# A change to a kernel

A Trainium2 kernel in Tile for eight cores. Each change is traced through the code before it is run; then its result is given, and at the end why.

## The inputs

From the reference program:

~~~python
kernel_name = 'mk_xattn_ffn_d1_seqx_r8_fc8fdf'
~~~

The reference program's inputs, by name, type and shape, before any split over the cores:

~~~text
x: bfloat16 [16, 64, 256]
ctx_2048: bfloat16 [16, 64, 256]
L0_xattn_w_in: bfloat16 [192, 64]
L0_xattn_b_in: bfloat16 [192]
L0_xattn_w_out: bfloat16 [64, 64]
L0_xattn_b_out: bfloat16 [64]
L0_xattn_w_ct: bfloat16 [64, 64]
L0_xattn_b_ct: bfloat16 [64]
L0_ffn_gate_w: bfloat16 [8, 256]
L0_ffn_w1: bfloat16 [8, 128, 256]
L0_ffn_w2: bfloat16 [8, 256, 128]
L0_ffn_w3: bfloat16 [8, 128, 256]
L0_ffn_ws1: bfloat16 [128, 256]
L0_ffn_ws2: bfloat16 [256, 128]
L0_ffn_ws3: bfloat16 [128, 256]
~~~

## The kernel

This version passes the check below.

~~~python
from concourse import mybir
from concourse.masks import make_identity
F32 = mybir.dt.float32
BF16 = mybir.dt.bfloat16
U32 = mybir.dt.uint32
ALU = mybir.AluOpType
ACTF = mybir.ActivationFunctionType
AX = mybir.AxisListType
ET = mybir.EngineType
LIMIT = 64.0 / 8.0**0.5
def input_shard_spec():
    b = (("core_a", "core_b", "hbm"), None, None)
    return {"x": b, "ctx_2048": b}
def kernel(tc, ins, outs):
    nc = tc.nc
    ins = {k: v[tuple(slice(None) for _ in v.shape)] for k, v in ins.items()}
    out = outs[0][:, :, :]
    with (
        tc.sbuf_pool(name="sb", bufs=1) as sb,
        tc.psum_pool(name="ps", bufs=1) as ps,
        tc.manual_schedule(engines={ET.PE, ET.DVE, ET.Activation, ET.Pool, ET.SP}),
    ):
        _body(tc, nc, ins, out, sb, ps)
def _body(tc, nc, ins, out, sb, ps):
    x = ins["x"].rearrange("b e t -> (b e) t")
    ctx = ins["ctx_2048"].rearrange("b e t -> (b e) t")
    w_in, b_in = ins["L0_xattn_w_in"], ins["L0_xattn_b_in"]
    w_out, b_out = ins["L0_xattn_w_out"], ins["L0_xattn_b_out"]
    w_ct, b_ct = ins["L0_xattn_w_ct"], ins["L0_xattn_b_ct"]
    gate_w = ins["L0_ffn_gate_w"]
    w1, w2, w3 = ins["L0_ffn_w1"], ins["L0_ffn_w2"], ins["L0_ffn_w3"]
    ws1, ws2, ws3 = ins["L0_ffn_ws1"], ins["L0_ffn_ws2"], ins["L0_ffn_ws3"]
    V, S, G, T, Y = nc.vector, nc.scalar, nc.gpsimd, nc.tensor, nc.sync
    def st(shape, dt, name):
        return sb.tile(shape, dt, name=name, tag=name)
    def pS(name, dt=F32):
        return ps.tile([128, 2, 512 if dt == F32 else 1024], dt, name=name, tag="S", bufs=3)
    def pO(c, name, dt=F32):
        return ps.tile([128, 512 if dt == F32 else 1024], dt, name=name, tag=f"o{c}", bufs=1)
    x_sb = st([128, 256], BF16, "x_sb")
    wq = st([128, 2, 64], BF16, "wq")
    wv = st([128, 2, 64], BF16, "wv")
    brow = st([128, 5, 2, 64], BF16, "brow")
    bd4s = st([128, 544], BF16, "bd4s")
    bd4 = bd4s[:, 0:512].rearrange("p (j f) -> p j f", j=4)
    def diag(t, u):
        return t[:].rearrange("p (j f) -> p j f", f=136)[:, :, 64 * u : 64 * u + 64].rearrange(
            "p j (h r) -> p j h r", r=32)[:, :, :, 0:8]
    bd = st([128, 5, 128], BF16, "bd")
    bc = st([128, 3, 1], BF16, "bc")
    bv = bc[:, 2, :]
    gw = st([8, 256], BF16, "gw")
    ctx_sb = st([128, 256], BF16, "ctx_sb")
    w1T = st([128, 2, 1152], BF16, "w1T")
    w3T = st([128, 2, 1152], BF16, "w3T")
    w2T = st([128, 1, 2304], BF16, "w2T")
    S.dma_start(out=wv[0:64, :, :], in_=w_in[128:192, :].unsqueeze(1).to_broadcast([64, 2, 64]))
    S.dma_start(out=wv[64:128, :, :], in_=w_out.unsqueeze(1).to_broadcast([64, 2, 64]))
    S.preload_act_table_set("natural_log_exp_and_others")
    Y.dma_start(out=x_sb[:], in_=x)
    Y.dma_start(out=wq[:], in_=w_in[0:128, :].unsqueeze(1).to_broadcast([128, 2, 64]))
    ones = st([128, 256], BF16, "ones")
    V.memset(ones[:], 1.0)
    V.memset(bd4s[:], 0.0)
    for d in range(2):
        Y.dma_start(out=bc[64 * d : 64 * d + 64, :, :], in_=b_in.rearrange("(a e o) -> e a o", a=3, o=1))
    ident = st([128, 128], BF16, "ident")
    make_identity(nc, ident[:])
    def brow_dma(a, na, src):
        Y.dma_start(out=brow[0:1, a : a + na, :, :],
                    in_=src.rearrange("(o a u e) -> o a u e", o=1, a=na, u=1).to_broadcast([1, na, 2, 64]))
    V.memset(bd[:], 0.0)
    eps = st([128, 1], F32, "eps")
    V.memset(eps[:], 1e-5)
    brow_dma(3, 1, b_out)
    Y.dma_start(out=gw[:], in_=gate_w)
    Y.dma_start(out=ctx_sb[:], in_=ctx)
    for d in range(2):
        Y.dma_start(out=bd[64 * d : 64 * d + 64, 4, 64 * d : 64 * d + 64], in_=w_ct)
    brow_dma(4, 1, b_ct)
    Y.dma_start_transpose(out=w1T[:, :, 0:128], in_=ws1)
    Y.dma_start_transpose(out=w3T[:, :, 0:128], in_=ws3)
    Y.dma_start_transpose(out=w1T[:, :, 128:1152], in_=w1.rearrange("e i d -> (e i) d"))
    Y.dma_start_transpose(out=w3T[:, :, 128:1152], in_=w3.rearrange("e i d -> (e i) d"))
    Y.dma_start_transpose(out=w2T[:, :, 0:256], in_=ws2)
    Y.dma_start_transpose(out=w2T[:, :, 256:2304], in_=w2.rearrange("e d i -> (e d) i"))
    mside = st([128, 64], BF16, "mside")
    mmain = st([128, 128], BF16, "mmain")
    vp = st([128, 2, 4, 4, 32], BF16, "vp")
    vs = st([128, 2, 4, 4, 32], BF16, "vs")
    onesp = st([128, 4, 32], BF16, "onesp")
    oness = st([128, 2, 4, 32], BF16, "oness")
    jmask = st([128, 4], F32, "jmask")
    bqm = st([128, 4], F32, "bqm")
    V.tensor_reduce(out=jmask[:], in_=ident[:].rearrange("p (g j d) -> p j g d", g=4, j=4), axis=AX.XY, op=ALU.add)
    G.tensor_tensor(out=bqm[:], in0=jmask[:], in1=bc[:, 0, :].to_broadcast([128, 4]), op=ALU.mult)
    G.affine_select(out=mmain[:], in_=ones[:, 0:128], pattern=[[1, 128]], compare_op=ALU.is_ge,
                    fill=0.0, base=64, channel_multiplier=-1)
    G.affine_select(out=mmain[:], in_=mmain[:], pattern=[[-1, 128]], compare_op=ALU.is_ge,
                    fill=0.0, base=64, channel_multiplier=1)
    G.affine_select(out=mside[0:64, :], in_=ones[0:64, 0:64], pattern=[[1, 64]], compare_op=ALU.is_ge,
                    fill=0.0, base=0, channel_multiplier=-1)
    G.affine_select(out=mside[64:128, :], in_=ones[64:128, 0:64], pattern=[[-1, 64]], compare_op=ALU.is_ge,
                    fill=0.0, base=0, channel_multiplier=1)
    G.memset(vs[:], 0.0)
    iota8 = st([128, 8], F32, "iota8")
    G.iota(iota8[:], pattern=[[1, 8]], base=0, channel_multiplier=0, allow_small_or_imprecise_dtypes=True)
    V.memset(onesp[:], 0.0)
    V.memset(oness[:], 0.0)
    for j in range(4):
        V.memset(onesp[:, j, 8 * j : 8 * j + 8], 1.0)
    for a in range(2):
        V.tensor_copy(out=oness[64 * a : 64 * a + 64, a], in_=onesp[64 * a : 64 * a + 64])
    stats1 = st([128, 6], F32, "stats1")
    mv1 = st([128, 2], F32, "mv1")
    stats2 = st([128, 2, 6], F32, "stats2")
    mv2 = st([128, 2], F32, "mv2")
    def ln_rstd(mv, n):
        lv = st([128, 1], F32, "lv" + n)
        rstd = st([128, 1], F32, "rstd" + n)
        S.activation(out=lv[:], in_=mv[:, 1:2], func=ACTF.Ln, bias=eps[:])
        S.activation(out=rstd[:], in_=lv[:], func=ACTF.Exp, scale=-0.5)
        return rstd
    def ln_apply(src, dst, mv, rstd):
        V.tensor_scalar(out=dst, in0=src, scalar1=mv[:, 0:1], scalar2=rstd[:], op0=ALU.subtract, op1=ALU.mult)
    dup = lambda t: t[:].rearrange("p a e -> p (a e)")
    warm = pS("warm")
    def dummy(t, k, n=128):
        for _ in range(k):
            T.matmul(t[:, 0, 0:n], ones[:, 0:128], ones[:, 0:n], start=True, stop=True)
    tp = pO(1, "tp", BF16)
    dummy(warm, 10, 256)
    tp2 = pO(0, "tp2", BF16)
    T.transpose(tp[:, 0:128], dup(wq), ident[:])
    T.transpose(tp2[:, 0:128], dup(wv), ident[:])
    dummy(warm, 3, 256)
    V.bn_stats(out=stats1[:], in_=x_sb[:])
    V.bn_aggr(out=mv1[:], in_=stats1[:])
    tq = tp[:, 0:128].rearrange("p (a e) -> p a e", a=2)
    tq2 = tp2[:, 0:128].rearrange("p (a e) -> p a e", a=2)
    rstd1 = ln_rstd(mv1, "1")
    hb = [slice(0, 64), slice(64, 128)]
    for d in range(2):
        V.tensor_copy(out=bd[hb[d], 0:2, hb[d]], in_=tq[hb[d]])
    for d in range(2):
        S.copy(out=bd[hb[d], 2:4, hb[d]], in_=tq2[hb[d]])
    xn = st([128, 256], BF16, "xn")
    ln_apply(x_sb[:], xn[:], mv1, rstd1)
    for d in range(2):
        V.tensor_copy(out=diag(bd4s, d)[hb[d]], in_=tq[hb[d], 0, :].rearrange("p (h j d) -> p j h d", h=2, j=4))
    b2 = brow[:].rearrange("p a b e -> p a (b e)")
    kq = pO(1, "kq")
    qo = [pS(f"qx{j}")[:, 0, 0:256] for j in range(3)] + [pO(0, "qx3")[:, 0:256]]
    T.matmul(kq[:, 0:256], bd[:, 1, :], xn[:], start=True, stop=True)
    for j in range(4):
        T.matmul(qo[j], bd4[:, j, :], xn[:], start=True, stop=True)
    V.memset(vp[:], 0.0)
    kT = st([128, 256], BF16, "kT")
    qm = st([128, 4, 256], BF16, "qm")
    gwT = st([128, 2, 2, 8], BF16, "gwT")
    V.tensor_copy(out=kT[:], in_=kq[:, 0:256])
    def q_act(j):
        S.activation(out=qm[:, j, :], in_=qo[j], func=ACTF.Identity, bias=bqm[:, j : j + 1])
    def q_dve(j):
        V.tensor_scalar_add(out=qm[:, j, :], in0=qo[j], scalar1=bqm[:, j : j + 1])
    q_act(0)
    q_dve(1)
    q_act(2)
    q_dve(3)
    SC = 1.0 / (8.0 ** 0.5)
    lnD = st([128, 256], F32, "lnD")
    rD = st([128, 256], F32, "rD")
    on = st([128, 256], BF16, "on")
    yT = st([128, 256], BF16, "yT")
    x2 = st([128, 256], F32, "x2")
    nb = st([128, 1], F32, "nb")
    bcol = st([128, 1], F32, "bcol")
    bctx = st([128, 256], BF16, "bctx")
    x2p = {}
    def x2_0(c):
        cs = slice(128 * c, 128 * c + 128)
        T.matmul(x2p[c], b2[0:1, 4, :], ones[0:1, 0:128], start=True, stop=False, skip_group_check=True)
        T.matmul(x2p[c], ident[:], x_sb[:, cs], start=False, stop=False, skip_group_check=True)
        T.matmul(x2p[c], bd[:, 4, :], bctx[:, cs], start=False, stop=False, skip_group_check=True)
    def x2_1(c):
        cs = slice(128 * c, 128 * c + 128)
        T.matmul(x2p[c], bd[:, 4, :], yT[:, cs], start=False, stop=True, skip_group_check=True)
    babs = st([128, 1], F32, "babs")
    def attention(n):
        od = {}
        started = set()
        def od_of(c):
            if c not in od:
                od[c] = pO(c, f"od{c}{n}")
            return od[c][:, 0:256].rearrange("p (a q) -> p a q", a=2)
        def pv_mm(c, g, dst, lhs, rhs, qs, last):
            first = (c, g) not in started
            started.add((c, g))
            T.matmul(od_of(c)[32 * g : 32 * g + 32, dst, qs], lhs, rhs, start=first, stop=last, skip_group_check=True)
        def s_mm(out, r, j, ks, qs):
            T.matmul(out, kT[r, ks], qm[r, j, qs], start=True, stop=True)
        def s_main(c, jp):
            ss = [pS(f"s{c}{jp}{pr}{n}") for pr in range(2)]
            cs = slice(128 * c, 128 * c + 128)
            for jj in range(2):
                for g in range(4):
                    s_mm(ss[g // 2][:, g % 2, 128 * jj : 128 * jj + 128], slice(32 * g, 32 * g + 32), 2 * jp + jj, cs, cs)
            return ss
        def s_side():
            ss = [pS(f"ss{pr}{n}") for pr in range(2)]
            for j in range(4):
                for g in range(4):
                    r = slice(32 * g, 32 * g + 32)
                    o_ = ss[g // 2][:, g % 2, 64 * j : 64 * j + 64]
                    s_mm(o_[0:64], r, j, slice(128, 192), slice(64, 128))
                    s_mm(o_[64:128], r, j, slice(64, 128), slice(128, 192))
            return ss
        def e(ss, mask, w, nm_):
            pms = []
            for pr in range(2):
                src = ss[pr][:, :, 0:256]
                p0 = st([128, 2, 256], BF16, f"p0{nm_}{pr}")
                pm = st([128, 2, 256], BF16, f"pm{nm_}{pr}")
                S.activation(out=p0[:], in_=src, func=ACTF.Exp, scale=SC)
                V.tensor_tensor(out=pm[:].rearrange("p g (j f) -> p (g j) f", f=w),
                                in0=p0[:].rearrange("p g (j f) -> p (g j) f", f=w),
                                in1=mask[:].unsqueeze(1).to_broadcast([128, 512 // w, w]), op=ALU.mult)
                pms.append(pm)
            return pms
        def v_main(pms, c, jp):
            for jj in range(2):
                j = 2 * jp + jj
                for dst in (1, 0):
                    for g in range(4):
                        pv_mm(c, g, dst, vp[:, c, g, j, :] if dst == 0 else onesp[:, j, :],
                              pms[g // 2][:, g % 2, 128 * jj : 128 * jj + 128], slice(0, 128),
                              j == 3 and dst == 0)
        def v_side(pms, a):
                for j in range(4):
                    for dst in (1, 0):
                        for g in range(4):
                            pv_mm(a, g, dst, vs[:, a, g, j, :] if dst == 0 else oness[:, a, j, :],
                                  pms[g // 2][:, g % 2, 64 * j : 64 * j + 64], slice(64 - 64 * a, 128 - 64 * a),
                                  False)
        def norm_a(c):
            cs = slice(128 * c, 128 * c + 128)
            S.activation(out=lnD[:, cs], in_=od_of(c)[:, 1], func=ACTF.Ln)
            S.activation(out=rD[:, cs], in_=lnD[:, cs], func=ACTF.Exp, scale=-1.0)
        def norm_b(c):
            cs = slice(128 * c, 128 * c + 128)
            V.tensor_tensor(out=on[:, cs], in0=od_of(c)[:, 0], in1=rD[:, cs], op=ALU.mult)
        po = {}
        def proj_a(c):
            cs = slice(128 * c, 128 * c + 128)
            T.matmul(po[c][:, 0, 0:128], bd[:, 3, :], on[:, cs], start=True, stop=True)
        def proj_b(c):
            cs = slice(128 * c, 128 * c + 128)
            V.scalar_tensor_tensor(out=yT[:, cs], in0=po[c][:, 0, 0:128], scalar=nb[:], in1=ctx_sb[:, cs],
                                   op0=ALU.max, op1=ALU.mult)
        def proj_c(c):
            V.bn_stats(out=stats2[:, c, :], in_=x2p[c])
            S.copy(out=x2[:, 128 * c : 128 * c + 128], in_=x2p[c])
        qkmax = st([128, 2], F32, "qkmax")
        s0 = s_main(0, 0)
        V.tensor_reduce(out=qkmax[:, 0:1], in_=kT[:], axis=AX.X, op=ALU.max, apply_absolute_value=True)
        s1 = s_side()
        pv = pO(0, "pv")
        for c in range(2):
            cs = slice(128 * c, 128 * c + 128)
            T.matmul(pv[:, cs], xn[:, cs], bd[:, 2, :], start=True, stop=True)
        T.matmul(pv[:, 256:257], bd[:, 3, :], bv, start=True, stop=False)
        T.matmul(pv[:, 256:257], b2[0:1, 3, :], ones[0:1, 0:1], start=False, stop=True)
        vpf = vp[:].rearrange("p c g j f -> p (c g) (j f)")
        vsrc = pv[:, 0:256].rearrange("p (cg j d) -> p cg j d", cg=8, j=4)
        for j in range(4):
            V.tensor_copy(out=vpf[:, :, 40 * j : 40 * j + 8], in_=vsrc[:, :, j, :])
        V.tensor_scalar_mul(out=nb[:], in0=pv[:, 256:257], scalar1=-1.0)
        G.tensor_copy(out=vs[0:64, 0], in_=vp[0:64, 1])
        G.tensor_copy(out=vs[64:128, 1], in_=vp[64:128, 0])
        G.tensor_scalar(out=bcol[:], in0=nb[:], scalar1=-1.0, scalar2=None, op0=ALU.mult)
        G.tensor_scalar(out=bctx[:], in0=ctx_sb[:], scalar1=bcol[:], scalar2=None, op0=ALU.mult)
        gp = pO(0, "gp", BF16)
        for c in range(2):
            T.transpose(gp[:, 8 * c : 8 * c + 8], gw[:, 128 * c : 128 * c + 128], ident[0:8, 0:8])
        p0 = e(s0, mmain, 128, "a")
        gpv = gp[:, 0:16].rearrange("p (c e) -> p c e", c=2)
        V.tensor_copy(out=gwT[:, :, 0, :], in_=gpv)
        V.tensor_scalar_mul(out=gwT[:, :, 1, :], in0=gpv, scalar1=-0.5)
        p1 = e(s1, mside, 64, "c")
        s2 = s_main(0, 1)
        v_main(p0, 0, 0)
        p2 = e(s2, mmain, 128, "b")
        s3 = s_main(1, 0)
        qu = pO(1, "qu")
        T.matmul(qu[:, 0:256], bd[:, 0, :], xn[:], start=True, stop=True)
        v_side(p1, 0)
        p3 = e(s3, mmain, 128, "d")
        s4 = s_main(1, 1)
        V.tensor_reduce(out=babs[:], in_=bc[:, 0, :], axis=AX.X, op=ALU.max, apply_absolute_value=True)
        V.tensor_reduce(out=qkmax[:, 1:2], in_=qu[:, 0:256], axis=AX.X, op=ALU.max, apply_absolute_value=True)
        v_side(p1, 1)
        v_main(p2, 0, 1)
        p4 = e(s4, mmain, 128, "e")
        norm_a(0)
        v_main(p3, 1, 0)
        norm_b(0)
        v_main(p4, 1, 1)
        for c in range(2):
            x2p[c] = od[c][:, 256:384]
            po[c] = pS(f"po{c}{n}")
        wm = pS("wm")
        dummy(wm, 2)
        proj_a(0)
        norm_a(1)
        x2_0(0)
        proj_b(0)
        dummy(wm, 4)
        x2_1(0)
        norm_b(1)
        dummy(wm, 3)
        proj_a(1)
        x2_0(1)
        proj_b(1)
        proj_c(0)
        dummy(wm, 4)
        x2_1(1)
        proj_c(1)
        dummy(wm, 12)
        return qkmax
    qkmax = attention("")
    prod = st([128, 1], F32, "prod")
    pmax = st([1, 1], F32, "pmax")
    flag = st([1, 1], mybir.dt.int32, "flag")
    G.tensor_tensor(out=babs[:], in0=babs[:], in1=qkmax[:, 1:2], op=ALU.add)
    G.tensor_tensor(out=prod[:], in0=qkmax[:, 0:1], in1=babs[:], op=ALU.mult)
    G.tensor_reduce(out=pmax[:], in_=prod[:], axis=AX.C, op=ALU.max)
    G.tensor_scalar(out=flag[:], in0=pmax[:], scalar1=LIMIT, scalar2=None, op0=ALU.is_gt)
    def tail(ds, o):
        S.activation(out=lnD[:], in_=ds[:], func=ACTF.Ln)
        S.activation(out=rD[:], in_=lnD[:], func=ACTF.Exp, scale=-1.0)
        V.tensor_tensor(out=on[:], in0=o, in1=rD[:], op=ALU.mult)
        pt = pS("ptf")
        T.matmul(pt[:, 0, 0:256], bd[:, 3, :], on[:], start=True, stop=True)
        V.scalar_tensor_tensor(out=yT[:], in0=pt[:, 0, 0:256], scalar=nb[:], in1=ctx_sb[:], op0=ALU.max, op1=ALU.mult)
        for c in range(2):
            x2_0(c)
            x2_1(c)
            V.bn_stats(out=stats2[:, c, :], in_=x2p[c])
            S.copy(out=x2[:, 128 * c : 128 * c + 128], in_=x2p[c])
    unsafe = nc.values_load(flag[0:1, 0:1], min_val=0, max_val=1)
    with tc.If(unsafe != 0):
        _row_max_fallback(nc, st, pS, pO, ident, ones, kT, qm, vp, tail)
    xn2 = st([128, 256], BF16, "xn2")
    V.bn_aggr(out=mv2[:], in_=stats2[:])
    rstd2 = ln_rstd(mv2, "2")
    S.preload_act_table_set("silu_and_others")
    wm = pS("wm2")
    xtp = pS("xtp", BF16)
    xnT = st([128, 2, 128], BF16, "xnT")
    dummy(wm, 24)
    for c in range(2):
        cs = slice(128 * c, 128 * c + 128)
        ln_apply(x2[:, cs], xn2[:, cs], mv2, rstd2)
        T.transpose(xtp[:, 0, cs], xn2[:, cs], ident[:])
    V.tensor_copy(out=xnT[:], in_=xtp[:, 0, 0:256].rearrange("p (c f) -> p c f", c=2))
    dummy(wm, 6)
    pg = [pO(0, "pg0"), pO(1, "pg1")]
    for a in range(2):
        for c in range(2):
            T.matmul(pg[a][:, 0:16], xnT[:, c, :], gwT[:, c].rearrange("p a e -> p (a e)"), start=(c == 0), stop=(c == 1))
    hs = []
    def h_mm(gi):
        h = pS(f"h{gi}")
        for a, w in ((0, w1T), (1, w3T)):
            for k in range(3):
                for c in range(2):
                    T.matmul(h[:, a, 128 * k : 128 * k + 128], w[:, c, (3 * gi + k) * 128 : (3 * gi + k + 1) * 128],
                             xnT[:, c, :], start=(c == 0), stop=(c == 1))
        hs.append(h)
    m8 = st([128, 8], F32, "m8")
    nmh = st([128, 1], F32, "nmh")
    t8 = st([128, 8], F32, "t8")
    den = st([128, 8], F32, "den")
    r8 = st([128, 8], F32, "r8")
    p8 = st([128, 8], F32, "p8")
    sm = st([128, 1], F32, "sm")
    rs = st([128, 1], F32, "rs")
    lr = st([128, 8], F32, "lr")
    cb = st([128, 8], F32, "cb")
    comb = st([128, 9], BF16, "comb")
    ix = st([128, 8], U32, "ix")
    sl = st([128, 9 * 128], BF16, "sl")
    u = st([128, 9 * 128], BF16, "u")
    gT = st([128, 9 * 128], BF16, "gT")
    cbs = st([128, 9 * 128], BF16, "cbs")
    g3 = [slice(384 * i, 384 * i + 384) for i in range(3)]
    def silu(gi):
        S.activation(out=sl[:, g3[gi]], in_=hs[gi][:, 0, 0:384], func=ACTF.Silu)
    def umul(gi):
        V.tensor_tensor(out=u[:, g3[gi]], in0=sl[:, g3[gi]], in1=hs[gi][:, 1, 0:384], op=ALU.mult)
    h_mm(0)
    h_mm(1)
    V.tensor_reduce(out=nmh[:], in_=pg[0][:, 8:16], axis=AX.X, op=ALU.min)
    S.activation(out=t8[:], in_=pg[1][:, 0:8], func=ACTF.Tanh, bias=nmh[:], scale=0.5)
    V.max(out=m8[:], in_=pg[0][:, 0:8])
    V.max_index(out=ix[:], in_max=m8[:], in_values=pg[0][:, 0:8])
    V.tensor_scalar(out=lr[:], in0=iota8[:], scalar1=ix[:, 0:1], scalar2=None, op0=ALU.is_equal)
    V.scalar_tensor_tensor(out=cb[:], in0=iota8[:], scalar=ix[:, 1:2], in1=lr[:], op0=ALU.is_equal, op1=ALU.add)
    V.tensor_scalar(out=den[:], in0=t8[:], scalar1=-1.0, scalar2=1.0, op0=ALU.mult, op1=ALU.add)
    V.reciprocal(out=r8[:], in_=den[:])
    V.tensor_scalar(out=p8[:], in0=r8[:], scalar1=-0.5, scalar2=0.0, op0=ALU.add, op1=ALU.add, accum_out=sm[:])
    V.tensor_tensor(out=comb[:, 1:9], in0=p8[:], in1=cb[:], op=ALU.mult)
    V.tensor_copy(out=comb[:, 0:1], in_=sm[:])
    silu(0)
    umul(0)
    silu(1)
    cB = [pO(0, "cB0"), pO(1, "cB1")]
    def cb_mm(gi, out):
        for k in range(3):
            e = 3 * gi + k
            T.matmul(out[:, 128 * k : 128 * k + 128], comb[:, e : e + 1].to_broadcast([128, 128]), ident[:],
                     start=True, stop=True)
    cb_mm(0, cB[0])
    cb_mm(1, cB[1])
    umul(1)
    V.reciprocal(out=rs[:], in_=sm[:])
    S.copy(out=cbs[:, g3[0]], in_=cB[0][:, 0:384])
    G.tensor_tensor(out=gT[:, g3[0]], in0=u[:, g3[0]], in1=cbs[:, g3[0]], op=ALU.mult)
    h_mm(2)
    cB2 = pO(0, "cB2")
    cb_mm(2, cB2)
    silu(2)
    S.copy(out=cbs[:, g3[1]], in_=cB[1][:, 0:384])
    umul(2)
    V.tensor_tensor(out=gT[:, g3[1]], in0=u[:, g3[1]], in1=cbs[:, g3[1]], op=ALU.mult)
    S.copy(out=cbs[:, g3[2]], in_=cB2[:, 0:384])
    V.tensor_tensor(out=gT[:, g3[2]], in0=u[:, g3[2]], in1=cbs[:, g3[2]], op=ALU.mult)
    py = pS("py")
    order = [0, 1, 2, 3, 4, 5, 6, 7, 8]
    for k in order:
        T.matmul(py[:, 0, 0:256], gT[:, 128 * k : 128 * k + 128], w2T[:, 0, 256 * k : 256 * k + 256],
                 start=(k == order[0]), stop=(k == order[-1]))
    yo = st([128, 256], BF16, "yo")
    V.scalar_tensor_tensor(out=yo[:], in0=py[:, 0, 0:256], scalar=rs[:], in1=x2[:], op0=ALU.mult, op1=ALU.add)
    every = st([128, 8, 256], BF16, "every")
    with tc.collective(replica_groups=[list(range(8))], shared_outs=[every[:]], sems=1) as cc:
        (recv,) = cc.sems
        cc.remote_dma_broadcast_einops(every[:], yo[:], remote_sem=recv, repeat="R p f -> S p R f")
        cc.wait_inc(recv, 16, acquire=[every[:]])
    Y.dma_start(out=out.rearrange("(r b) e t -> (b e) r t", r=8), in_=every[:])
def _row_max_fallback(nc, st, pS, pO, ident, ones, kT, qm, vp, tail):
    V, S, G, T = nc.vector, nc.scalar, nc.gpsimd, nc.tensor
    band = st([128, 2, 256], BF16, "band")
    G.memset(band[:], 1.0)
    for c in range(2):
        for sg in (1, -1):
            G.affine_select(out=band[:, c, :], in_=band[:, c, :], pattern=[[-sg, 256]], compare_op=ALU.is_ge,
                            fill=0.0, base=64 + sg * 128 * c, channel_multiplier=sg)
    off = st([128, 2, 256], F32, "off")
    V.tensor_scalar(out=off[:], in0=band[:], scalar1=-1.0, scalar2=1e30, op0=ALU.add, op1=ALU.mult)
    jm = st([128, 4], F32, "jm")
    V.tensor_reduce(out=jm[:], in_=ident[:].rearrange("p (g j d) -> p j g d", g=4, j=4), axis=AX.XY, op=ALU.add)
    km = st([128, 4, 256], BF16, "km")
    for j in range(4):
        V.tensor_scalar_mul(out=km[:, j, :], in0=kT[:], scalar1=jm[:, j : j + 1])
    qa = st([128, 256], BF16, "qa")
    qf = st([128, 256], F32, "qf")
    V.tensor_reduce(out=qf[:], in_=qm[:].rearrange("p j q -> p q j"), axis=AX.X, op=ALU.add)
    V.tensor_copy(out=qa[:], in_=qf[:])
    nmq = st([128, 2, 4, 32], BF16, "nmq")
    V.memset(nmq[:], 0.0)
    t = st([128, 4, 256], F32, "fbt")
    m = st([128, 2, 2], F32, "fbm")
    for jp in range(2):
        for pr in range(2):
            for c in range(2):
                s = pS(f"fb{jp}{pr}{c}")
                for gg in range(2):
                    r = slice(64 * pr + 32 * gg, 64 * pr + 32 * gg + 32)
                    T.matmul(s[:, gg, :], qa[r, 128 * c : 128 * c + 128],
                             km[r, 2 * jp : 2 * jp + 2, :].rearrange("p j k -> p (j k)"), start=True, stop=True)
                V.tensor_tensor(out=t[:], in0=s[:].rearrange("p g (j k) -> p (g j) k", j=2),
                                in1=off[:, c, :].unsqueeze(1).to_broadcast([128, 4, 256]), op=ALU.add)
                V.tensor_reduce(out=m[:].rearrange("p g j -> p (g j)"), in_=t[:], axis=AX.X, op=ALU.max)
                dst = nmq[:, c, 2 * pr : 2 * pr + 2, :].rearrange("p g (j r) -> p g j r", r=8)[:, :, 2 * jp : 2 * jp + 2, :]
                V.tensor_scalar_mul(out=dst[:, :, :, 0], in0=m[:], scalar1=-1.0)
                V.scalar_tensor_tensor(out=dst[:, :, :, 1], in0=m[:], scalar=-1.0, in1=dst[:, :, :, 0],
                                       op0=ALU.mult, op1=ALU.subtract)
    nmp = pS("nmp", BF16)
    for c in range(2):
        T.transpose(nmp[:, 0, 128 * c : 128 * c + 128], nmq[:, c].rearrange("p g r -> p (g r)"), ident[:])
    nm = st([128, 4, 256], BF16, "nm")
    for j in range(4):
        V.tensor_scalar_mul(out=nm[:, j, :], in0=nmp[:, 0, 0:256], scalar1=jm[:, j : j + 1])
    ds = st([128, 256], F32, "fbds")
    V.memset(ds[:], 0.0)
    od = pS("fbod")
    d, o = od[:, 0], od[:, 1, 0:256]
    for jp in range(2):
        for c in range(2):
            for pr in range(2):
                s = pS(f"fs{jp}{c}{pr}")
                for gg in range(2):
                    r = slice(64 * pr + 32 * gg, 64 * pr + 32 * gg + 32)
                    for l, src, first in ((kT[r, 128 * c : 128 * c + 128], qm, True), (ones[r, 0:128], nm, False)):
                        T.matmul(s[:, gg, :], l, src[r, 2 * jp : 2 * jp + 2, :].rearrange("p j k -> p (j k)"),
                                 start=first, stop=not first)
                cl = st([128, 2, 512], F32, "fbc")
                p = st([128, 4, 256], BF16, "fbp")
                V.tensor_scalar_min(out=cl[:], in0=s[:], scalar1=200.0)
                S.activation(out=p[:].rearrange("p a q -> p (a q)"), in_=cl[:].rearrange("p a q -> p (a q)"),
                             func=ACTF.Exp, scale=8.0**-0.5)
                V.tensor_tensor(out=p[:], in0=p[:], in1=band[:, c, :].unsqueeze(1).to_broadcast([128, 4, 256]),
                                op=ALU.mult)
                for gg in range(2):
                    g = 2 * pr + gg
                    gs = slice(32 * g, 32 * g + 32)
                    T.matmul(d[gs, :], ones[:, 0:32], p[:, 2 * gg : 2 * gg + 2, :].rearrange("p a q -> p (a q)"),
                             start=c == 0, stop=c == 1, skip_group_check=True)
                    for jj in range(2):
                        T.matmul(o[gs, :], vp[:, c, g, 2 * jp + jj, :], p[:, 2 * gg + jj, :],
                                 start=jp == 0 and c == 0 and jj == 0, stop=jp == 1 and c == 1 and jj == 1,
                                 skip_group_check=True)
        for jj in range(2):
            V.scalar_tensor_tensor(out=ds[:], in0=d[:, 256 * jj : 256 * jj + 256], scalar=jm[:, 2 * jp + jj : 2 * jp + jj + 1],
                                   in1=ds[:], op0=ALU.mult, op1=ALU.add)
    tail(ds, o)
~~~

## The check

Each version is built for the chip and then run in the instruction-level simulator with its race detector on. The run must end, and the outputs must be finite and agree with the reference within bounds. A version can fail by a data race, a semaphore race, a deadlock, NaN or inf, wrong values, a read of memory that it has not written, or a refusal by the build. The simulator fills memory that was never written with NaN and refuses most reads of bytes that still belong to an earlier tile. Tile gives a tile its slot at its first write; tiles of one tag take their slots in the order in which the code first writes them, while other ready work may be reordered; a deadlock over slots is found when the kernel is built.

## Change 1, to the kernel above

~~~diff
--- before.py
+++ after.py
@@ -54,8 +54,6 @@
     w1T = st([128, 2, 1152], BF16, "w1T")
     w3T = st([128, 2, 1152], BF16, "w3T")
     w2T = st([128, 1, 2304], BF16, "w2T")
-    S.dma_start(out=wv[0:64, :, :], in_=w_in[128:192, :].unsqueeze(1).to_broadcast([64, 2, 64]))
-    S.dma_start(out=wv[64:128, :, :], in_=w_out.unsqueeze(1).to_broadcast([64, 2, 64]))
     S.preload_act_table_set("natural_log_exp_and_others")
     Y.dma_start(out=x_sb[:], in_=x)
     Y.dma_start(out=wq[:], in_=w_in[0:128, :].unsqueeze(1).to_broadcast([128, 2, 64]))
@@ -66,6 +64,8 @@
         Y.dma_start(out=bc[64 * d : 64 * d + 64, :, :], in_=b_in.rearrange("(a e o) -> e a o", a=3, o=1))
     ident = st([128, 128], BF16, "ident")
     make_identity(nc, ident[:])
+    G.dma_start(out=wv[0:64, :, :], in_=w_in[128:192, :].unsqueeze(1).to_broadcast([64, 2, 64]))
+    G.dma_start(out=wv[64:128, :, :], in_=w_out.unsqueeze(1).to_broadcast([64, 2, 64]))
     def brow_dma(a, na, src):
         Y.dma_start(out=brow[0:1, a : a + na, :, :],
                     in_=src.rearrange("(o a u e) -> o a u e", o=1, a=na, u=1).to_broadcast([1, na, 2, 64]))
@@ -127,13 +127,12 @@
     warm = pS("warm")
     def dummy(t, k, n=128):
         for _ in range(k):
-            T.matmul(t[:, 0, 0:n], ones[:, 0:128], ones[:, 0:n], start=True, stop=True)
+            T.matmul(t[:, 0, 0:n] if len(t.shape) == 3 else t[:, 0:n], ones[:, 0:128], ones[:, 0:n], start=True, stop=True)
     tp = pO(1, "tp", BF16)
     dummy(warm, 10, 256)
     tp2 = pO(0, "tp2", BF16)
     T.transpose(tp[:, 0:128], dup(wq), ident[:])
-    T.transpose(tp2[:, 0:128], dup(wv), ident[:])
-    dummy(warm, 3, 256)
+    dummy(warm, 4, 256)
     V.bn_stats(out=stats1[:], in_=x_sb[:])
     V.bn_aggr(out=mv1[:], in_=stats1[:])
     tq = tp[:, 0:128].rearrange("p (a e) -> p a e", a=2)
@@ -150,15 +149,17 @@
         V.tensor_copy(out=diag(bd4s, d)[hb[d]], in_=tq[hb[d], 0, :].rearrange("p (h j d) -> p j h d", h=2, j=4))
     b2 = brow[:].rearrange("p a b e -> p a (b e)")
     kq = pO(1, "kq")
-    qo = [pS(f"qx{j}")[:, 0, 0:256] for j in range(3)] + [pO(0, "qx3")[:, 0:256]]
+    qo = [pS(f"qx{j}")[:, 0, 0:256] for j in range(3)] + [kq[:, 256:512]]
+    T.transpose(tp2[:, 0:128], dup(wv), ident[:])
     T.matmul(kq[:, 0:256], bd[:, 1, :], xn[:], start=True, stop=True)
-    for j in range(4):
+    for j in range(3):
         T.matmul(qo[j], bd4[:, j, :], xn[:], start=True, stop=True)
     V.memset(vp[:], 0.0)
     kT = st([128, 256], BF16, "kT")
     qm = st([128, 4, 256], BF16, "qm")
     gwT = st([128, 2, 2, 8], BF16, "gwT")
     V.tensor_copy(out=kT[:], in_=kq[:, 0:256])
+    T.matmul(qo[3], bd4[:, 3, :], xn[:], start=True, stop=True)
     def q_act(j):
         S.activation(out=qm[:, j, :], in_=qo[j], func=ACTF.Identity, bias=bqm[:, j : j + 1])
     def q_dve(j):
@@ -262,8 +263,6 @@
             S.copy(out=x2[:, 128 * c : 128 * c + 128], in_=x2p[c])
         qkmax = st([128, 2], F32, "qkmax")
         s0 = s_main(0, 0)
-        V.tensor_reduce(out=qkmax[:, 0:1], in_=kT[:], axis=AX.X, op=ALU.max, apply_absolute_value=True)
-        s1 = s_side()
         pv = pO(0, "pv")
         for c in range(2):
             cs = slice(128 * c, 128 * c + 128)
@@ -279,53 +278,56 @@
         G.tensor_copy(out=vs[64:128, 1], in_=vp[64:128, 0])
         G.tensor_scalar(out=bcol[:], in0=nb[:], scalar1=-1.0, scalar2=None, op0=ALU.mult)
         G.tensor_scalar(out=bctx[:], in0=ctx_sb[:], scalar1=bcol[:], scalar2=None, op0=ALU.mult)
-        gp = pO(0, "gp", BF16)
-        for c in range(2):
-            T.transpose(gp[:, 8 * c : 8 * c + 8], gw[:, 128 * c : 128 * c + 128], ident[0:8, 0:8])
+        s1 = s_side()
+        qu = pO(1, "qu")
+        dummy(qu, 8)
         p0 = e(s0, mmain, 128, "a")
-        gpv = gp[:, 0:16].rearrange("p (c e) -> p c e", c=2)
-        V.tensor_copy(out=gwT[:, :, 0, :], in_=gpv)
-        V.tensor_scalar_mul(out=gwT[:, :, 1, :], in0=gpv, scalar1=-0.5)
         p1 = e(s1, mside, 64, "c")
         s2 = s_main(0, 1)
+        dummy(qu, 8)
         v_main(p0, 0, 0)
         p2 = e(s2, mmain, 128, "b")
         s3 = s_main(1, 0)
-        qu = pO(1, "qu")
+        V.tensor_reduce(out=babs[:], in_=bc[:, 0, :], axis=AX.X, op=ALU.max, apply_absolute_value=True)
+        V.tensor_reduce(out=qkmax[:, 0:1], in_=kT[:], axis=AX.X, op=ALU.max, apply_absolute_value=True)
+        v_side(p1, 0)
         T.matmul(qu[:, 0:256], bd[:, 0, :], xn[:], start=True, stop=True)
-        v_side(p1, 0)
+        for c in range(2):
+            T.matmul(qu[:, 256 + 8 * c : 264 + 8 * c], gw[:, 128 * c : 128 * c + 128], ident[0:8, 0:8],
+                     start=True, stop=True)
         p3 = e(s3, mmain, 128, "d")
         s4 = s_main(1, 1)
-        V.tensor_reduce(out=babs[:], in_=bc[:, 0, :], axis=AX.X, op=ALU.max, apply_absolute_value=True)
         V.tensor_reduce(out=qkmax[:, 1:2], in_=qu[:, 0:256], axis=AX.X, op=ALU.max, apply_absolute_value=True)
+        gpv = qu[:, 256:272].rearrange("p (c e) -> p c e", c=2)
+        V.tensor_copy(out=gwT[:, :, 0, :], in_=gpv)
+        V.tensor_scalar_mul(out=gwT[:, :, 1, :], in0=gpv, scalar1=-0.5)
+        v_main(p2, 0, 1)
         v_side(p1, 1)
-        v_main(p2, 0, 1)
         p4 = e(s4, mmain, 128, "e")
         norm_a(0)
+        for c in range(2):
+            po[c] = pS(f"po{c}{n}")
+            x2p[c] = po[c][:, 1, 0:128]
+        x2_0(0)
         v_main(p3, 1, 0)
+        x2_0(1)
         norm_b(0)
         v_main(p4, 1, 1)
-        for c in range(2):
-            x2p[c] = od[c][:, 256:384]
-            po[c] = pS(f"po{c}{n}")
         wm = pS("wm")
-        dummy(wm, 2)
         proj_a(0)
         norm_a(1)
-        x2_0(0)
         proj_b(0)
         dummy(wm, 4)
         x2_1(0)
         norm_b(1)
-        dummy(wm, 3)
+        dummy(wm, 4)
         proj_a(1)
-        x2_0(1)
         proj_b(1)
         proj_c(0)
-        dummy(wm, 4)
+        dummy(wm, 6)
         x2_1(1)
         proj_c(1)
-        dummy(wm, 12)
+        dummy(wm, 6)
         return qkmax
     qkmax = attention("")
     prod = st([128, 1], F32, "prod")
@@ -342,7 +344,9 @@
         pt = pS("ptf")
         T.matmul(pt[:, 0, 0:256], bd[:, 3, :], on[:], start=True, stop=True)
         V.scalar_tensor_tensor(out=yT[:], in0=pt[:, 0, 0:256], scalar=nb[:], in1=ctx_sb[:], op0=ALU.max, op1=ALU.mult)
+        pt = pS("ptx")
         for c in range(2):
+            x2p[c] = pt[:, c, 0:128]
             x2_0(c)
             x2_1(c)
             V.bn_stats(out=stats2[:, c, :], in_=x2p[c])
@@ -357,13 +361,13 @@
     wm = pS("wm2")
     xtp = pS("xtp", BF16)
     xnT = st([128, 2, 128], BF16, "xnT")
-    dummy(wm, 24)
+    dummy(wm, 8)
     for c in range(2):
         cs = slice(128 * c, 128 * c + 128)
         ln_apply(x2[:, cs], xn2[:, cs], mv2, rstd2)
         T.transpose(xtp[:, 0, cs], xn2[:, cs], ident[:])
     V.tensor_copy(out=xnT[:], in_=xtp[:, 0, 0:256].rearrange("p (c f) -> p c f", c=2))
-    dummy(wm, 6)
+    dummy(wm, 4)
     pg = [pO(0, "pg0"), pO(1, "pg1")]
     for a in range(2):
         for c in range(2):
~~~

### Trace

1. The hunks, in order.
   - Hunks 1 and 2: the two loads of `wv` move from `S.dma_start` to `G.dma_start`, after `make_identity`.
   - Hunk 3: `dummy` accepts a two-dimensional tile. `T.transpose(tp2[:, 0:128], dup(wv), ident[:])` leaves its place, and `dummy(warm, 3, 256)` becomes 4.
   - Hunk 4: `qo[3]` becomes `kq[:, 256:512]` (tag `o1`) in place of an own `o0` tile. The `tp2` transpose reappears after the `qo` line, and the fourth q matmul follows the copy to `kT`.
   - Hunk 5: the `qkmax` reduction and `s_side()` move down.
   - Hunk 6: `gp` disappears. `qu` (tag `o1`) is written earlier by `dummy(qu, 8)` and takes the gate transposes as matmuls in columns 256:272. `x2p[c]` becomes `po[c][:, 1, 0:128]`, and `x2_0` comes earlier.
   - Hunk 7: the fallback tail takes `ptx` (tag `S`) for `x2p`.
   - Hunk 8: fewer warming matmuls.

2. The `wv` loads. They write `wv[0:64]` and `wv[64:128]`, both halves, before the transpose that reads `dup(wv)`. There is no cast: source and destination are both bfloat16, and a plain DMA from the Pool queue is legal by the Trainium skill's page "DMA: Bandwidth & Descriptors". No other name reads `wv`. Tile supplies the semaphore between load and transpose. This place closes.

3. `dummy`. For `warm` the shape has three entries and the old slice is taken. For `qu`, shape `[128, 512]`, the slice is `t[:, 0:n]` with n = 128, which lies within one bank. Legal for PE.

4. The moved transpose of `tp2`. Which lines lie between its old place and its new one? The old-file numbering of the diff settles it. Hunk 3 covers old lines 127 to 139 and ends on `tq = ...`. Hunk 4 begins at old line 150, the `V.tensor_copy(out=diag(bd4s, d)...` line. Lines 140 to 149 are therefore unchanged: `tq2`, `rstd1`, `hb`, the V loop, the S loop, `xn`, `ln_apply`, `for d`. That makes ten lines, as the numbers require.
   Among them stands:
   `S.copy(out=bd[hb[d], 2:4, hb[d]], in_=tq2[hb[d]])`
   with `tq2 = tp2[:, 0:128].rearrange(...)`. It now comes before `T.transpose(tp2[:, 0:128], dup(wv), ident[:])`.

5. Does any other instruction write `tp2` earlier? The trips are d = 0, reading `tp2[0:64, 0:128]`, and d = 1, reading `tp2[64:128, 0:128]`. The lines naming `tp2` are `tp2 = pO(0, "tp2", BF16)`, the `tq2` view, and the transpose. The only writer is the transpose. `tp` is a different tile with tag `o1`. `dummy(warm, ...)` writes a slot of tag `S`. So at the two `S.copy` trips `tp2` has had no write at all.

6. Could Tile move the transpose in front of the copies? Dependencies are tracked from the access history in code order. When the copy is recorded there is no writer, hence no read-after-write edge. The transpose, recorded later, can only get a write-after-read edge on the copy, which puts it behind. All five engines are also listed in `manual_schedule`. A reordering that gave the copy its data would have to invert code order on one tile, and no printed line asks for that.

7. What does the copy meet? `tp2` is the first tile of tag `o0`, and a tile gets its slot at its first write, so at the copy it has none. If the bytes are addressed anyway, that bank of `o0` has never been written and is NaN-filled in the simulator. Either way this is a read of memory never written. Downstream, `bd[hb[d], 2:4, hb[d]]` feeds `pv` through `bd[:, 2, :]` and `proj_a` through `bd[:, 3, :]`, so the wrong bytes would reach v, the output projection and every output. The late transpose produces a `tp2` that no later line reads.

8. `kq` and `qo[3]`. `kq[:, 0:256]` is written by the k matmul and copied to `kT` by DVE. Then the fourth matmul writes `kq[:, 256:512]`. Both share a bank, so DVE read and PE write must not overlap. Tile serializes pairs of engines on one bank within a tensor, and the matmul comes after the copy in code. `start=True` clears bits, not the k data. `q_dve(3)` reads it afterwards. Closed.

9. `qu` in `o1`. Its first write, `dummy(qu, 8)`, waits for the release of `kq`, whose last reader `q_dve(3)` stands earlier. `qu[:, 0:256]` is overwritten with `start=True` before the reduction, and columns 256:264 and 264:272 are written by the gate matmuls: `gw` is [8, 128] stationary, `ident[0:8, 0:8]` moving, output [128, 8]. `gpv` reads exactly 256:272. The first write of `od1` is `v_side(p1, 1)`, now after the `gwT` copies, the last readers of `qu`. No cycle.

10. `S` slots. `s0` takes two and `s1` needs two of three, so its second tile waits for the first exponential of `s0`. ACT reaches that without help from later PE work. At the end the sequence is `s4[0], s4[1], po0, po1, wm`. `po0` waits on `s3[1]` (exponential in `p3`), and `po1` and `wm` wait on `p4`, which is written earlier. No circular wait.

11. `x2p`. `x2_0(c)` opens the group in bank 1 of `po[c]`, `proj_a` uses bank 0, and `x2_1` closes bank 1. By the Trainium skill's page "PSUM — Partial Sum Buffer", `first_mm` clears only the bank holding the output, so the partial sum survives `proj_a`. `bctx` is written by Pool well before. In the fallback, `fbod`, `ptf` and `ptx` fit the three slots. Closed.

12. Weighing. The one fault found is the `S.copy` of `tq2` before the only write of `tp2`. It holds on every schedule that follows code order, and it is met early, before attention. The builder may report it itself as a tile read before its first write, or the simulator may report the uninitialised read. A plain NaN finding or a refusal of another kind is the next likeliest label. The forecast is a read of memory never written.

Verdict before the run: it reads memory that it has not written, or goes out of bounds (chance of passing: 3 in 100).

### Result

The version read memory that it had not written, or went out of bounds.

~~~text
concourse.bass_interp.WorkerFailure: Worker process crashed during simulation: 1 (exit code 1), 2 (exit code 1), 3 (exit code 1), 4 (exit code 1), 5 (exit code 1), 6 (exit code 1), 7 (exit code 1), 8 (exit code 1)
Worker 1 raised RuntimeError: Attempt to read data for psum tensor tp2_185 (id: 3) accessed memory that's uninitialized
(The other workers' errors are in this exception's `raised`, and on stderr.)
~~~

## Trying a fix

Steps 4, 5 and 7 already found this fault. The message's psum tensor `tp2_185` is the tile `tp2`, read by `S.copy` through `tq2` before the moved transpose writes it. A repair must put write before read; moving the copy loop keeps the transpose late, as the change intended.

~~~diff
--- before.py
+++ after.py
@@ -142,6 +142,4 @@
     for d in range(2):
         V.tensor_copy(out=bd[hb[d], 0:2, hb[d]], in_=tq[hb[d]])
-    for d in range(2):
-        S.copy(out=bd[hb[d], 2:4, hb[d]], in_=tq2[hb[d]])
     xn = st([128, 256], BF16, "xn")
     ln_apply(x_sb[:], xn[:], mv1, rstd1)
@@ -152,4 +150,6 @@
     qo = [pS(f"qx{j}")[:, 0, 0:256] for j in range(3)] + [kq[:, 256:512]]
     T.transpose(tp2[:, 0:128], dup(wv), ident[:])
+    for d in range(2):
+        S.copy(out=bd[hb[d], 2:4, hb[d]], in_=tq2[hb[d]])
     T.matmul(kq[:, 0:256], bd[:, 1, :], xn[:], start=True, stop=True)
     for j in range(3):
~~~

Both copies now follow the only write of `tp2`. They still precede `pv`, the next tile of tag `o0` and the first reader of `bd[:, 2, :]`, so neither slot order nor data suffers. The k and q matmuls use only parts 1 and `bd4`. The remaining risk is a fault hidden by the early stop, in the shared bank of `kq`, the gate columns of `qu` or the new home of `x2p`; the order of each looks sound. Chance of passing: 87 in 100.

The patched version passed the check.

The pass confirms that the build, the race detector and the value check accept the copies behind the transpose; the patched version was not run on a chip. The patch cures the fault and gives up no part of the change. The copies still stand before `q_act(0)` in ScalarE's order, so that activation stays behind the `wv` loads. Returning the transpose to its old place would also mend it, but undoes its move.

## Why change 1 failed

The rule comes from Tile, which draws dependencies from the accesses in code order: a read recorded before the tile's only write gets no wait on that write. In the original kernel the transpose stood before the copies, which protected these lines.

A chip would be harmed: the Trainium skill's page "PSUM — Partial Sum Buffer" states that nothing resets the data within a process, so `bd[:, 2, :]` and `bd[:, 3, :]`, the v and output-projection weights, would take whatever PSUM held. Not run there.

The trace in hindsight. The forecast was right, and by the real cause. Step 4 decided it by placing the reader ahead of the moved write, step 5 showed the single writer, and step 6 ruled out a rescue by reordering. The result settles the doubt left in steps 7 and 12: the build went through and the simulator raised the uninitialised read.

The checks in steps 8 to 11 on `kq`, `qu`, the `S` slots and `x2p` agree with the pass of the patched version, since the patch touches none of those lines. What the fallback of step 11 computes is less firmly settled, because no output shows that the `tc.If` arm ran.

To carry over. When a change moves a write of a tile later, in PSUM or SBUF, find every reader that needs that write, views under other names such as `tq2` included, in the unchanged lines between the old and new place.
